# A change to a kernel

A Trainium2 kernel in Tile for eight cores. Each change is traced through the code before it is run; then its result is given, and at the end why.

## The inputs

From the reference program:

~~~python
kernel_name = 'mk_adaln_ffn_d1_seqx_r4_560e10'
~~~

The reference program's inputs, by name, type and shape, before any split over the cores:

~~~text
x: bfloat16 [16, 256, 256]
condB_zX: bfloat16 [16]
condB_zY: bfloat16 [16]
condB_zR: bfloat16 [16]
L0_ffn_ln1_w: bfloat16 [256]
L0_ffn_ln1_b: bfloat16 [256]
L0_ffn_in_proj_w: bfloat16 [768, 256]
L0_ffn_in_proj_b: bfloat16 [768]
L0_ffn_out_proj_w: bfloat16 [256, 256]
L0_ffn_out_proj_b: bfloat16 [256]
L0_ffn_ln2_w: bfloat16 [256]
L0_ffn_ln2_b: bfloat16 [256]
L0_ffn_router_w: bfloat16 [8, 256]
L0_ffn_w1: bfloat16 [8, 256, 512]
L0_ffn_w2: bfloat16 [8, 512, 256]
~~~

## The kernel

This version passes the check below.

~~~python
import concourse.bass as bass
from concourse import mybir
from concourse.libnrt import (
    PhysicalAddress,
    get_dma_mask_from_physical,
    logical_to_physical_core_id,
)
BF = mybir.dt.bfloat16
F32 = mybir.dt.float32
ACT = mybir.ActivationFunctionType
ALU = mybir.AluOpType
AX = mybir.AxisListType.X
NEG = -1.0e30
EPS = 1e-5
GT = 2
NG = 4 // GT
def bc(ap, axis, n):
    shape = list(ap.shape)
    shape[axis] = n
    return ap.broadcast_to(shape)
class InOrder:
    engine_order = True
    def __init__(self, tc, engine):
        self.tc, self.engine = tc, engine
    def __getattr__(self, name):
        call = getattr(self.engine, name)
        if not self.engine_order:
            return call
        return lambda *a, **k: self.tc.keep_in_program_order(call(*a, **k))
def input_shard_spec():
    return {}
def kernel(tc, ins, outs):
    nc = tc.nc
    x = ins["x"]
    out = outs[0]
    w = {k[len("L0_ffn_"):]: v for k, v in ins.items() if k.startswith("L0_ffn_")}
    pid = nc.sync.partition_id()
    V, A, T = InOrder(tc, nc.vector), InOrder(tc, nc.scalar), InOrder(tc, nc.tensor)
    with (
        tc.sbuf_pool(name="const", bufs=1) as cp,
        tc.sbuf_pool(name="work", bufs=2) as wp,
        tc.sbuf_pool(name="hmid", bufs=6) as hp,
        tc.psum_pool(name="acc", bufs=1) as ap_,
        tc.psum_pool(name="ps", bufs=4) as pp,
    ):
        xs = cp.tile([128, 4, 256], BF, name="xs")
        halo = cp.tile([128, 2, 256], BF, name="halo")
        z3 = cp.tile([128, 3], BF, name="z3")
        buf = nc.dram_tensor("gathered", [16, 256, 256], BF)
        vecs = cp.tile([10, 128], BF, name="vecs")
        vecs2 = cp.tile([4, 128], BF, name="vecs2")
        bo_row = cp.tile([1, 256], BF, name="bo_row")
        win = cp.tile([128, 6, 256], BF, name="win")
        wo = cp.tile([128, 2, 256], BF, name="wo")
        rw = cp.tile([8, 256], BF, name="rw")
        w1 = cp.tile([128, 8, 2, 512], BF, name="w1")
        w2 = cp.tile([128, 8, 4, 256], BF, name="w2")
        def mm(*a, **k):
            return T.matmul(*a, **k)
        zero = cp.tile([128, 512], BF, name="zero")
        V.memset(zero[:], 0.0)
        def warm(n, out):
            for _ in range(n):
                mm(out, lhsT=zero[:, 0:128], rhs=zero[:, 0 : out.shape[1]], start=True, stop=True, skip_group_check=True)
        warm(12, pp.tile([128, 512], F32, name="idle", tag="ps")[:])
        for i, k in enumerate(("condB_zX", "condB_zY", "condB_zR")):
            nc.scalar.dma_start(out=z3[:, i : i + 1], in_=bc(ins[k][:].unsqueeze(1), 1, 8).unsqueeze(2))
        nc.sync.dma_start(
            out=xs[:].rearrange("p t f -> p (t f)"),
            in_=x[:, bass.ds(pid * 32, 32), :].rearrange("s (b t) f -> s b (t f)", t=4),
        )
        nc.scalar.dma_start(out=win[:], in_=w["in_proj_w"][:, :].rearrange("(a p) f -> p a f", p=128))
        nc.scalar.preload_act_table(ACT.Exp)
        V.memset(halo[:], 0.0)
        why = "pid is in range(8): the row is 32 pid - 1 or 32 pid + 32, reflected at the two ends"
        lo = nc.s_assert_within(pid * 32 + (pid == 0) * 2 - 1, 1, 223, skip_runtime_bounds_check_because=why)
        hi = nc.s_assert_within(pid * 32 + 32 - (pid == 7) * 2, 32, 254, skip_runtime_bounds_check_because=why)
        nc.sync.dma_start(out=halo[0:128:8, 0, :], in_=x[:, bass.ds(lo, 1), :].rearrange("s o f -> s (o f)"))
        nc.sync.dma_start(out=halo[7:128:8, 1, :], in_=x[:, bass.ds(hi, 1), :].rearrange("s o f -> s (o f)"))
        nc.sync.dma_start(out=wo[:], in_=w["out_proj_w"][:, :].rearrange("(a p) f -> p a f", p=128))
        for e in range(8):
            nc.sync.dma_start(out=w1[:, e], in_=w["w1"][e].rearrange("(k p) f -> p k f", p=128))
            nc.sync.dma_start(out=w2[:, e], in_=w["w2"][e].rearrange("(p c) h -> p c h", c=4))
        def msk(name, shape, pattern, cm, base=0, fill_in=1.0, op=ALU.is_equal, fill=0.0, dt=BF):
            t = cp.tile(shape, dt, name=name)
            nc.gpsimd.memset(t[:], fill_in)
            nc.gpsimd.affine_select(
                out=t[:], in_=t[:], pattern=pattern, compare_op=op, fill=fill, base=base, channel_multiplier=cm
            )
            return t
        ident = msk("ident", [128, 128], [[-1, 128]], 1)
        mask8 = cp.tile([128, 8], F32, name="mask8")
        nc.gpsimd.memset(mask8[:], 1.0)
        nc.gpsimd.affine_select(
            out=mask8[:], in_=mask8[:], pattern=[[-16, 8]], compare_op=ALU.is_ge, fill=0.0, base=0, channel_multiplier=1
        )
        nc.gpsimd.affine_select(
            out=mask8[:], in_=mask8[:], pattern=[[16, 8]], compare_op=ALU.is_ge, fill=0.0, base=15,
            channel_multiplier=-1,
        )
        sqc = cp.tile([128, 8], F32, name="sqc")
        nc.gpsimd.iota(sqc[:], pattern=[[-16, 8]], base=0, channel_multiplier=1, allow_small_or_imprecise_dtypes=True)
        ski = cp.tile([128, 16], F32, name="ski")
        nc.gpsimd.iota(ski[:], pattern=[[1, 16]], base=0, channel_multiplier=0, allow_small_or_imprecise_dtypes=True)
        sdn = msk("sdn", [128, 128], [[-1, 128]], 1, base=1)
        nc.gpsimd.affine_select(
            out=sdn[:], in_=sdn[:], pattern=[[0, 16], [1, 8]], compare_op=ALU.not_equal, fill=0.0, base=0,
            channel_multiplier=0,
        )
        sup = msk("sup", [128, 128], [[-1, 128]], 1, base=-1)
        nc.gpsimd.affine_select(
            out=sup[:], in_=sup[:], pattern=[[0, 16], [1, 8]], compare_op=ALU.not_equal, fill=0.0, base=-7,
            channel_multiplier=0,
        )
        ones1 = cp.tile([1, 128], BF, name="ones1")
        nc.gpsimd.memset(ones1[:], 1.0)
        nhalf = cp.tile([128, 2], F32, name="nhalf")
        nc.gpsimd.memset(nhalf[:], -0.5)
        r = 0
        for k in ("ln1_w", "ln1_b", "in_proj_b"):
            n = w[k].shape[0] // 128
            nc.gpsimd.dma_start(out=vecs[r : r + n, :], in_=w[k][:].rearrange("(a p) -> a p", p=128))
            r += n
        r = 0
        for k in ("ln2_w", "ln2_b"):
            nc.gpsimd.dma_start(out=vecs2[r : r + 2, :], in_=w[k][:].rearrange("(a p) -> a p", p=128))
            r += 2
        nc.gpsimd.dma_start(out=bo_row[:], in_=w["out_proj_b"][:].unsqueeze(0))
        nc.gpsimd.dma_start(out=rw[:], in_=w["router_w"][:, :])
        sqv = cp.tile([128, 1], F32, name="sqv")
        sqm = cp.tile([128, 8], F32, name="sqm")
        V.tensor_tensor(out=sqm[:], in0=sqc[:], in1=mask8[:], op=ALU.mult)
        V.reduce_sum(out=sqv[:], in_=sqm[:], axis=AX)
        caus1 = cp.tile([128, 16], BF, name="caus1")
        V.tensor_scalar(
            out=caus1[:], in0=ski[:], scalar1=sqv[:], scalar2=NEG, op0=ALU.is_gt, op1=ALU.mult
        )
        caus = cp.tile([128, 32, 16], BF, name="caus")
        V.tensor_copy(out=caus[:], in_=bc(caus1[:].unsqueeze(1), 1, 32))
        x2 = cp.tile([128, 4, 256], BF, name="x2")
        for h in range(2):
            A.activation(out=x2[:, 2 * h : 2 * h + 2, :], in_=xs[:, 2 * h : 2 * h + 2, :], func=ACT.Square)
        z32 = cp.tile([128, 3], F32, name="z32")
        V.tensor_copy(out=z32[:], in_=z3[:])
        zx, zy, zr = z32[:, 0:1], z32[:, 1:2], z32[:, 2:3]
        def diag(name, src, col, neg=False):
            t = cp.tile([128, 128], BF, name=name)
            if neg:
                V.tensor_scalar(out=t[:], in0=src[:], scalar1=col, scalar2=-1.0, op0=ALU.mult, op1=ALU.mult)
            else:
                V.tensor_scalar(out=t[:], in0=src[:], scalar1=col, scalar2=None, op0=ALU.mult)
            return t
        dcv = cp.tile([128, 4], F32, name="dcv")
        dcb = cp.tile([128, 1], BF, name="dcb")
        dy = diag("dy", ident, zy)
        V.tensor_tensor(out=dcv[:, 0:1], in0=zx, in1=zy, op=ALU.add)
        sdz = diag("sdz", sdn, zy)
        V.scalar_tensor_tensor(
            out=dcv[:, 1:2], in0=dcv[:, 0:1], scalar=-2.0, in1=zr, op0=ALU.mult, op1=ALU.add
        )
        dx = diag("dx", ident, zx)
        V.tensor_copy(out=dcb[:], in_=dcv[:, 1:2])
        drn = diag("drn", ident, zr, neg=True)
        V.tensor_copy(out=dcv[:, 2:3], in_=dcb[:])
        suz = diag("suz", sup, zy)
        V.tensor_tensor(out=dcv[:, 3:4], in0=dcv[:, 1:2], in1=dcv[:, 2:3], op=ALU.subtract)
        dch = diag("dch", ident, dcv[:, 2:3])
        dcl = diag("dcl", ident, dcv[:, 3:4])
        cols = cp.tile([128, 10], F32, name="cols")
        cols2 = cp.tile([128, 4], F32, name="cols2")
        def columns(dst, src, n):
            vp = pp.tile([128, 16], BF, name="vp", tag="ps")
            T.transpose(vp[:, 0:n], src[:], ident[0:n, 0:n])
            return lambda: V.tensor_copy(out=dst[:], in_=vp[:, 0:n])
        def acc(o, l, r_, start=False):
            mm(o, lhsT=l, rhs=r_, start=start, stop=True, skip_group_check=True)
        wT = cp.tile([128, 2, 768], BF, name="wT")
        def transposed_weights(part):
            tps = []
            for kc in range(2):
                tp = pp.tile([128, 3, 128], BF, name="tp", tag="ps")
                for j in range(3):
                    a = part * 3 + j
                    T.transpose(tp[:, j, :], win[:, a, kc * 128 : kc * 128 + 128], ident[:])
                tps.append(tp)
            for kc in range(2):
                (V.tensor_copy if part else A.copy)(
                    out=wT[:, kc, part * 384 : part * 384 + 384], in_=tps[kc][:].rearrange("p j f -> p (j f)")
                )
        X = [ap_.tile([128, 256], F32, name=f"X{t}") for t in range(4)]
        def cond(t):
            Xn, xt = X[t], xs[:, t, :]
            below = (sdz, xs[:, 3, :]) if t == 0 else (dy, xs[:, t - 1, :])
            above = (suz, xs[:, 0, :]) if t == 3 else (dy, xs[:, t + 1, :])
            acc(Xn[:], below[0][:], below[1], start=True)
            acc(Xn[:], above[0][:], above[1])
            acc(Xn[:, 1:256], dx[:], xs[:, t, 0:255])
            acc(Xn[:, 0:255], dx[:], xs[:, t, 1:256])
            acc(Xn[:, 0:256:255], dx[:], xs[:, t, 1:255:253])
            acc(Xn[:], drn[:], x2[:, t, :])
            acc(Xn[:], dch[:], xt)
            acc(Xn[:], dcl[:], xt)
            if t == 0:
                acc(Xn[:], dy[:], halo[:, 0, :])
            if t == 3:
                acc(Xn[:], dy[:], halo[:, 1, :])
        def Xt(t):
            return X[t][:]
        N = GT * 128
        NB = GT * 8
        st_ = [dict() for _ in range(NG)]
        def norm_stats(g, name):
            st = wp.tile([128, GT, 6], F32, name=name + "st")
            mv = wp.tile([128, GT, 2], F32, name=name + "mv")
            rs = wp.tile([128, GT], F32, name=name + "rs")
            for t in range(GT):
                V.bn_stats(out=st[:, t, :], in_=Xt(g * GT + t))
                V.bn_aggr(out=mv[:, t, :], in_=st[:, t, :])
                V.tensor_scalar(out=rs[:, t : t + 1], in0=mv[:, t, 1:2], scalar1=EPS, scalar2=None, op0=ALU.add)
                nc.gpsimd.tensor_tensor(
                    out=rs[:, t : t + 1], in0=rs[:, t : t + 1], in1=nhalf[:, 0:1], op=ALU.pow
                )
            st_[g][name + "mv"], st_[g][name + "rs"] = mv, rs
        def norm_T(g, name):
            mv, rs = st_[g][name + "mv"], st_[g][name + "rs"]
            nm = wp.tile([128, 1], F32, name=name + "nm")
            hn = wp.tile([128, GT, 256], BF, name=name + "hn")
            V.scalar_tensor_tensor(
                out=nm[:], in0=mv[:, 0, 0:1], scalar=-1.0, in1=rs[:, 0:1], op0=ALU.mult, op1=ALU.mult
            )
            A.activation(
                out=hn[:, 0, :], in_=Xt(g * GT), func=ACT.Identity, scale=rs[:, 0:1], bias=nm[:]
            )
            for t in range(1, GT):
                V.tensor_scalar(
                    out=hn[:, t, :], in0=Xt(g * GT + t), scalar1=mv[:, t, 0:1], scalar2=rs[:, t : t + 1],
                    op0=ALU.subtract, op1=ALU.mult,
                )
            tp = [pp.tile([128, N], BF, name=name + "tp", tag="ps") for _ in range(2)]
            for t in range(GT):
                for kc in range(2):
                    T.transpose(
                        tp[kc][:, t * 128 : t * 128 + 128], hn[:, t, kc * 128 : kc * 128 + 128], ident[:]
                    )
            st_[g][name + "tp"] = tp
        def front_T(g):
            tp = st_[g]["atp"]
            hnT = wp.tile([128, 2, N], BF, name="hnT")
            for kc in range(2):
                o = hnT[:, kc, :].rearrange("p (t b s) -> p t b s", t=GT, b=8)
                i = tp[kc][:].rearrange("p (t s b) -> p t b s", t=GT, b=8)
                sc, bi = cols[:, kc : kc + 1], cols[:, 2 + kc : 3 + kc]
                if kc == 0 and g == 0:
                    A.activation(out=o, in_=i, func=ACT.Identity, scale=sc, bias=bi)
                else:
                    V.tensor_scalar(out=o, in0=i, scalar1=sc, scalar2=bi, op0=ALU.mult, op1=ALU.add)
            st_[g]["hnT"] = hnT
        def project(g, which, n=0):
            hnT = st_[g]["hnT"]
            if which < 2:
                o = wp.tile([128, 2, N], BF, name="qk"[which] + "T")
            else:
                o = wp.tile([128, NB, 2, 16], BF, name="vT")
            for hf in range(2):
                ps = pp.tile([128, N], F32, name="qkv", tag="ps")
                if hf == 0:
                    warm(n, ps[:])
                for kc in range(2):
                    o0 = which * 256 + hf * 128
                    mm(
                        ps[:], lhsT=wT[:, kc, o0 : o0 + 128], rhs=hnT[:, kc, :], start=(kc == 0), stop=(kc == 1),
                    )
                bias = cols[:, 4 + which * 2 + hf : 5 + which * 2 + hf]
                if which == 0 and hf == 1 and g == 0:
                    V.tensor_scalar(out=o[:, hf, :], in0=ps[:], scalar1=bias, scalar2=None, op0=ALU.add)
                elif which < 2:
                    A.activation(out=o[:, hf, :], in_=ps[:], func=ACT.Identity, bias=bias)
                else:
                    A.activation(
                        out=o[:, :, hf, :], in_=ps[:].rearrange("p (b s) -> p b s", s=16),
                        func=ACT.Identity, bias=bias,
                    )
            st_[g][("qT", "kT", "vT")[which]] = o
        def expand(dst, src, engines):
            later = []
            for h in range(8):
                o, m = dst[:, :, h, :], mask8[:, h : h + 1]
                if engines[h] == "v":
                    later.append(
                        lambda o=o, m=m: V.tensor_scalar(out=o, in0=src, scalar1=m, scalar2=None, op0=ALU.mult)
                    )
                elif engines[h] == "p":
                    nc.gpsimd.tensor_scalar(out=o, in0=src, scalar1=m, scalar2=None, op0=ALU.mult)
                else:
                    A.activation(out=o, in_=src, func=ACT.Copy, scale=m)
            return later
        def queries_x(g):
            qx = wp.tile([128, 2 * NB, 8, 16], BF, name="qx")
            st_[g]["qx"] = qx
            return expand(
                qx, st_[g]["qT"][:].rearrange("p f (b s) -> p (f b) s", s=16), "avvvvvvv" if g == 0 else "avvvvvpp"
            )
        def scores_mask(g, n):
            S = pp.tile([128, NB, 2, 16], F32, name="S", tag="ps")
            warm(n, S[:].rearrange("p b f k -> p (b f k)"))
            acc(S[:], ident[:], caus[:, 0 : 2 * NB, :].rearrange("p (b f) k -> p b f k", f=2), start=True)
            st_[g]["S"] = S
        def scores(g):
            qx, kT, S = st_[g]["qx"], st_[g]["kT"], st_[g]["S"]
            for b in range(NB):
                for hf in range(2):
                    acc(
                        S[:, b, hf, :], qx[:, hf * NB + b].rearrange("p h s -> p (h s)"),
                        kT[:, hf, b * 16 : b * 16 + 16],
                    )
            st_[g]["Sv"] = S[:].rearrange("p b f k -> p (b f) k")
        def values(g):
            vn = wp.tile([128, 2 * N], BF, name="vn")
            V.transpose(out=vn[:], in_=st_[g]["vT"][:].rearrange("p b f s -> p (b f s)"))
            st_[g]["vn"] = vn
        def values_x(g):
            vx = wp.tile([128, 2 * NB, 8, 16], BF, name="vx")
            st_[g]["vx"] = vx
            return expand(vx, st_[g]["vn"][:].rearrange("p (c d) -> p c d", d=16), "avvvappp" if g == 0 else "vvvvpppp")
        def less_max(g):
            Sv = st_[g]["Sv"]
            nmx = wp.tile([128, 2 * NB], BF, name="nmx")
            V.tensor_reduce(out=nmx[:], in_=Sv, axis=AX, op=ALU.max, negate=True)
            acc(Sv, ident[:], bc(nmx[:].unsqueeze(2), 2, 16))
        def exps(g):
            pe = wp.tile([128, 2 * NB, 16], BF, name="pe")
            A.activation(out=pe[:], in_=st_[g]["Sv"], func=ACT.Exp, scale=0.25)
            st_[g]["pe"] = pe
        def probs(g, between):
            pe = st_[g]["pe"]
            between = iter(between)
            sm = wp.tile([128, 2 * NB], F32, name="sm")
            V.reduce_sum(out=sm[:], in_=pe[:], axis=AX)
            next(between, int)()
            rc = wp.tile([128, 2 * NB], BF, name="rc")
            with nc.allow_low_precision("the probabilities are rounded to bf16 for the matmul"):
                V.reciprocal(out=rc[:], in_=sm[:])
            next(between, int)()
            pn = wp.tile([128, 2 * NB, 16], BF, name="pn")
            V.tensor_tensor(out=pn[:], in0=pe[:], in1=bc(rc[:].unsqueeze(2), 2, 16), op=ALU.mult)
            for f in between:
                f()
            pT = wp.tile([128, 2 * N], BF, name="pT")
            V.transpose(out=pT[:], in_=pn[:].rearrange("p c k -> p (c k)"))
            st_[g]["pT"] = pT
        def attend(g, n=0):
            pT, vx = st_[g]["pT"], st_[g]["vx"]
            po = [pp.tile([128, N], F32, name="po", tag="ps") for _ in range(2)]
            warm(n, po[0][:])
            for hp_ in range(2):
                for b in range(NB):
                    c0 = b * 32 + hp_ * 16
                    acc(
                        po[hp_][:, b * 16 : b * 16 + 16], vx[:, b * 2 + hp_].rearrange("p h d -> p (h d)"),
                        pT[:, c0 : c0 + 16], start=(b == 0),
                    )
            aT = wp.tile([128, 2, N], BF, name="aT")
            for hp_ in range(2):
                o = aT[:, hp_, :].rearrange("p (t s b) -> p t b s", t=GT, b=8)
                i = po[hp_][:].rearrange("p (t b s) -> p t b s", t=GT, b=8)
                if hp_ == 0:
                    A.copy(out=o, in_=i)
                else:
                    V.tensor_copy(out=o, in_=i)
            st_[g]["aT"] = aT
        def out_proj(g):
            aT = st_[g]["aT"]
            for t in range(GT):
                for hp_ in range(2):
                    acc(Xt(g * GT + t), aT[:, hp_, t * 128 : t * 128 + 128], woT[:, hp_, :])
                acc(Xt(g * GT + t), ones1[:], bo_row[:])
        def ffn_T(g):
            tp = st_[g]["ftp"]
            hT = cp.tile([128, 2, N], BF, name=f"h2T{g}")
            for kc in range(2):
                sc, bi = cols2[:, kc : kc + 1], cols2[:, 2 + kc : 3 + kc]
                if kc == 0 and g:
                    A.activation(out=hT[:, kc, :], in_=tp[kc][:], func=ACT.Identity, scale=sc, bias=bi)
                else:
                    V.tensor_scalar(
                        out=hT[:, kc, :], in0=tp[kc][:], scalar1=sc, scalar2=bi, op0=ALU.mult, op1=ALU.add
                    )
            st_[g]["hT"] = hT
        def route(g, between=(), ahead=None):
            between = iter(between)
            hT = st_[g]["hT"]
            lg = pp.tile([128, GT, 8], F32, name="lg", tag="ps")
            for t in range(GT):
                for kc in range(2):
                    mm(
                        lg[:, t, :], lhsT=hT[:, kc, t * 128 : t * 128 + 128], rhs=rT[:, kc, :],
                        start=(t == 0 and kc == 0), stop=(kc == 1), skip_group_check=True,
                    )
            top = wp.tile([128, GT, 8], F32, name="top")
            ld = wp.tile([128, GT, 8], F32, name="ld")
            ge = wp.tile([128, GT, 8], F32, name="ge")
            for t in range(GT):
                V.max(out=top[:, t, :], in_=lg[:, t, :])
            V.tensor_tensor(out=ld[:], in0=lg[:], in1=bc(top[:, :, 0:1], 2, 8), op=ALU.subtract)
            if ahead:
                ahead()
            th = wp.tile([128, GT, 8], F32, name="th")
            A.activation(out=th[:], in_=ld[:], func=ACT.Tanh, scale=0.5)
            V.tensor_tensor(out=ge[:], in0=lg[:], in1=bc(top[:, :, 1:2], 2, 8), op=ALU.is_ge)
            de = wp.tile([128, GT, 8], F32, name="de")
            next(between, int)()
            V.tensor_scalar(out=de[:], in0=th[:], scalar1=-1.0, scalar2=1.0, op0=ALU.mult, op1=ALU.add)
            next(between, int)()
            V.reciprocal(out=de[:], in_=de[:])
            ex = wp.tile([128, GT, 8], F32, name="ex")
            V.scalar_tensor_tensor(
                out=ex[:], in0=th[:], scalar=1.0, in1=de[:], op0=ALU.add, op1=ALU.mult
            )
            es = wp.tile([128, GT], F32, name="es")
            next(between, int)()
            V.reduce_sum(out=es[:], in_=ex[:], axis=AX)
            er = wp.tile([128, GT], F32, name="er")
            next(between, int)()
            V.reciprocal(out=er[:], in_=es[:])
            V.tensor_tensor(out=ge[:], in0=ge[:], in1=ex[:], op=ALU.mult)
            gt = cp.tile([128, GT, 8], F32, name=f"gt{g}")
            V.tensor_tensor(out=gt[:], in0=ge[:], in1=bc(er[:].unsqueeze(2), 2, 8), op=ALU.mult)
            st_[g]["gt"] = gt
        def ffn(t):
            g, tt = divmod(t, GT)
            cols_ = slice(tt * 128, tt * 128 + 128)
            hms = {}
            def first(e):
                hT = st_[g]["hT"]
                ps = pp.tile([128, 4, 128], F32, name="w1p", tag="ps")
                for fc in range(4):
                    for kc in range(2):
                        mm(
                            ps[:, fc, :], lhsT=w1[:, e, kc, :].rearrange("p (m c) -> p c m", c=4)[:, fc, :],
                            rhs=hT[:, kc, cols_], start=(fc == 0 and kc == 0), stop=(kc == 1),
                            skip_group_check=True,
                        )
                hm = hp.tile([128, 4, 128], BF, name="hm")
                A.activation(out=hm[:], in_=ps[:], func=ACT.Gelu)
                hms[e] = hm
            def second(e):
                y, gt = X[g * GT + e % 2], st_[g]["gt"]
                for fc in range(4):
                    acc(y[:], hms[e][:, fc, :], w2[:, e, fc, :], start=(fc == 0))
                V.scalar_tensor_tensor(
                    out=mine[t][:] if e == 7 else xr[t][:], in0=y[:], scalar=gt[:, tt, e : e + 1], in1=xr[t][:],
                    op0=ALU.mult, op1=ALU.add,
                )
            ahead = 2
            for e in range(ahead):
                first(e)
                yield
            for e in range(8):
                if e + ahead < 8:
                    first(e + ahead)
                second(e)
                yield
        xr = [cp.tile([128, 256], F32, name=f"xr{t}") for t in range(4)]
        mine = [cp.tile([128, 256], BF, name=f"mine{t}") for t in range(4)]
        def residual(g):
            for t in reversed(range(g * GT, g * GT + GT)):
                V.tensor_tensor(out=xr[t][:], in0=Xt(t), in1=xs[:, t, :], op=ALU.add)
        def tile_rows(d, t):
            return d.rearrange("s (rb t) f -> t (s rb) f", t=4)[t]
        def emit(cc, t):
            land = lands[t]
            recv = cc.sems[t]
            for arm in tc.SwitchCoreId([mybir.EngineType.Pool, mybir.EngineType.SP], n=256):
                rank = arm.logical % 8
                first = arm.logical - rank
                def phys(lg):
                    return logical_to_physical_core_id(lg, arm.node_id_4, trn_type="TRN2")
                home = phys(first)
                to = PhysicalAddress.from_phys(home, node_id=arm.node_id_4)
                cc.remote_dma(
                    buf[:, rank * 32 : rank * 32 + 32, :].rearrange("s (b t) f -> t s b f", t=4)[t],
                    mine[t][:], remote_sem=recv, pid=to.pnc, routing_id=to.rid,
                    dma_engine_mask=get_dma_mask_from_physical(arm.pa.phys, home),
                )
                if rank == 0:
                    total = sum(
                        get_dma_mask_from_physical(phys(first + r), home).bit_count() for r in range(8)
                    )
                    cc.wait_inc(recv, total, acquire=[land])
                    nc.sync.dma_start(out=tile_rows(out[:, :, :], t), in_=land)
        cond(0)
        cond(1)
        transposed_weights(0)
        norm_stats(0, "a")
        cols_copy = columns(cols, vecs, 10)
        cols_copy()
        transposed_weights(1)
        cond(2)
        norm_T(0, "a")
        cond(3)
        front_T(0)
        project(0, 0)
        norm_stats(1, "a")
        for f in queries_x(0):
            f()
        project(0, 1)
        project(0, 2)
        scores_mask(0, 4)
        columns(cols2, vecs2, 4)()
        wop = cp.tile([128, 2, 2, 128], BF, name="wop")
        for a in range(2):
            for hpar in range(2):
                nc.gpsimd.tensor_copy(
                    out=wop[:, a, hpar, :].rearrange("o (g hf d) -> o g hf d", g=4, hf=2),
                    in_=wo[:, a, :].rearrange("o (hf g q d) -> o q g hf d", hf=2, g=4, q=2)[:, hpar],
                )
        woT = cp.tile([128, 2, 256], BF, name="woT")
        tp = pp.tile([128, 2, 256], BF, name="tp", tag="ps")
        for hpar in range(2):
            for a in range(2):
                T.transpose(tp[:, hpar, a * 128 : a * 128 + 128], wop[:, a, hpar, :], ident[:])
        A.copy(out=woT[:], in_=tp[:])
        rT = cp.tile([128, 2, 8], BF, name="rT")
        tp = pp.tile([128, 2, 8], BF, name="tp", tag="ps")
        for kc in range(2):
            T.transpose(tp[:, kc, :], rw[:, kc * 128 : kc * 128 + 128], ident[0:8, 0:8])
        A.copy(out=rT[:], in_=tp[:])
        scores(0)
        values(0)
        norm_T(1, "a")
        less_max(0)
        vx0 = values_x(0)
        exps(0)
        front_T(1)
        project(1, 0, 6)
        project(1, 1)
        probs(0, vx0)
        qx1 = queries_x(1)
        project(1, 2)
        for f in qx1[:4]:
            f()
        attend(0, 6)
        scores_mask(1, 2)
        for f in qx1[4:]:
            f()
        out_proj(0)
        scores(1)
        norm_stats(0, "f")
        less_max(1)
        norm_T(0, "f")
        residual(0)
        exps(1)
        tc.keep_in_program_order(nc.scalar.preload_act_table(ACT.Gelu))
        ffn_T(0)
        values(1)
        def ffn_group(g):
            for t in range(g * GT, g * GT + GT):
                yield from ffn(t)
                emit(cc, t)
        def run(it, n=100):
            for _ in range(n):
                if next(it, it) is it:
                    break
        it = ffn_group(0)
        def step():
            run(it, 1)
        vx1 = values_x(1)
        route(0, vx1, step)
        step()
        step()
        step()
        probs(1, [step, step])
        V.engine_order = A.engine_order = T.engine_order = False
        lands = [tile_rows(buf[:, :, :], t) for t in range(4)]
        with tc.collective(replica_groups=[list(range(8))], shared_outs=lands, sems=4) as cc:
            step()
            attend(1)
            step()
            out_proj(1)
            step()
            norm_stats(1, "f")
            step()
            norm_T(1, "f")
            residual(1)
            step()
            ffn_T(1)
            step()
            route(1)
            run(it)
            run(ffn_group(1))
~~~

## The check

Each version is built for the chip and then run in the instruction-level simulator with its race detector on. The run must end, and the outputs must be finite and agree with the reference within bounds. A version can fail by a data race, a semaphore race, a deadlock, NaN or inf, wrong values, a read of memory that it has not written, or a refusal by the build. The simulator fills memory that was never written with NaN and refuses most reads of bytes that still belong to an earlier tile. Tile gives a tile its slot at its first write; tiles of one tag take their slots in the order in which the code first writes them, while other ready work may be reordered; a deadlock over slots is found when the kernel is built. The race detector takes semaphore waits and drains, with what follows from them, as order. Queue order serves between TensorE's matmuls and transposes, except in the row-tile case below; on another engine it does not order a compute instruction's write after an earlier compute instruction's read, whatever the distance. It also counts as data races, when nothing orders them, two engines on one PSUM bank and 32-partition quadrant, reads included; two matmuls from different row tiles of one tiling mode into one bank and quadrant; and two Pool instructions in which different Q7 cores both read or both write the same 16 partitions, the cores being counted from each operand's start partition. A wait on an engine's compute instruction covers its earlier compute instructions. Most reads of SBUF or PSUM bytes last written under another tensor's name are refused, padding included.

## Change 1, to the kernel above

~~~diff
--- before.py
+++ after.py
@@ -1,3 +1,4 @@
+import itertools
 import concourse.bass as bass
 from concourse import mybir
 from concourse.libnrt import (
@@ -12,8 +13,7 @@
 AX = mybir.AxisListType.X
 NEG = -1.0e30
 EPS = 1e-5
-GT = 2
-NG = 4 // GT
+GROUPS = ((0,), (1,), (2, 3))
 def bc(ap, axis, n):
     shape = list(ap.shape)
     shape[axis] = n
@@ -184,37 +184,38 @@
                     T.transpose(tp[:, j, :], win[:, a, kc * 128 : kc * 128 + 128], ident[:])
                 tps.append(tp)
             for kc in range(2):
-                (V.tensor_copy if part else A.copy)(
+                (V.tensor_copy if part and kc else A.copy)(
                     out=wT[:, kc, part * 384 : part * 384 + 384], in_=tps[kc][:].rearrange("p j f -> p (j f)")
                 )
-        X = [ap_.tile([128, 256], F32, name=f"X{t}") for t in range(4)]
+        X = [ap_.tile([128, 1, 256], F32, name=f"X{t}") for t in range(2)]
+        X.append(ap_.tile([128, 2, 256], F32, name="X23"))
+        Y = ap_.tile([128, 256], F32, name="Y")
+        def Xt(t):
+            return X[min(t, 2)][:, max(t - 2, 0), :]
         def cond(t):
-            Xn, xt = X[t], xs[:, t, :]
+            Xn, xt = Xt(t), xs[:, t, :]
             below = (sdz, xs[:, 3, :]) if t == 0 else (dy, xs[:, t - 1, :])
             above = (suz, xs[:, 0, :]) if t == 3 else (dy, xs[:, t + 1, :])
-            acc(Xn[:], below[0][:], below[1], start=True)
-            acc(Xn[:], above[0][:], above[1])
+            acc(Xn, below[0][:], below[1], start=True)
+            acc(Xn, above[0][:], above[1])
             acc(Xn[:, 1:256], dx[:], xs[:, t, 0:255])
             acc(Xn[:, 0:255], dx[:], xs[:, t, 1:256])
             acc(Xn[:, 0:256:255], dx[:], xs[:, t, 1:255:253])
-            acc(Xn[:], drn[:], x2[:, t, :])
-            acc(Xn[:], dch[:], xt)
-            acc(Xn[:], dcl[:], xt)
+            acc(Xn, drn[:], x2[:, t, :])
+            acc(Xn, dch[:], xt)
+            acc(Xn, dcl[:], xt)
             if t == 0:
-                acc(Xn[:], dy[:], halo[:, 0, :])
+                acc(Xn, dy[:], halo[:, 0, :])
             if t == 3:
-                acc(Xn[:], dy[:], halo[:, 1, :])
-        def Xt(t):
-            return X[t][:]
-        N = GT * 128
-        NB = GT * 8
-        st_ = [dict() for _ in range(NG)]
+                acc(Xn, dy[:], halo[:, 1, :])
+        st_ = [dict() for _ in GROUPS]
         def norm_stats(g, name):
-            st = wp.tile([128, GT, 6], F32, name=name + "st")
-            mv = wp.tile([128, GT, 2], F32, name=name + "mv")
-            rs = wp.tile([128, GT], F32, name=name + "rs")
+            GT = len(GROUPS[g])
+            st = wp.tile([128, GT, 6], F32, name=name + "st" + str(GT))
+            mv = wp.tile([128, GT, 2], F32, name=name + "mv" + str(GT))
+            rs = wp.tile([128, GT], F32, name=name + "rs" + str(GT))
             for t in range(GT):
-                V.bn_stats(out=st[:, t, :], in_=Xt(g * GT + t))
+                V.bn_stats(out=st[:, t, :], in_=Xt(GROUPS[g][t]))
                 V.bn_aggr(out=mv[:, t, :], in_=st[:, t, :])
                 V.tensor_scalar(out=rs[:, t : t + 1], in0=mv[:, t, 1:2], scalar1=EPS, scalar2=None, op0=ALU.add)
                 nc.gpsimd.tensor_tensor(
@@ -222,18 +223,21 @@
                 )
             st_[g][name + "mv"], st_[g][name + "rs"] = mv, rs
         def norm_T(g, name):
+            GT = len(GROUPS[g])
+            N = GT * 128
             mv, rs = st_[g][name + "mv"], st_[g][name + "rs"]
-            nm = wp.tile([128, 1], F32, name=name + "nm")
-            hn = wp.tile([128, GT, 256], BF, name=name + "hn")
-            V.scalar_tensor_tensor(
-                out=nm[:], in0=mv[:, 0, 0:1], scalar=-1.0, in1=rs[:, 0:1], op0=ALU.mult, op1=ALU.mult
-            )
-            A.activation(
-                out=hn[:, 0, :], in_=Xt(g * GT), func=ACT.Identity, scale=rs[:, 0:1], bias=nm[:]
-            )
-            for t in range(1, GT):
+            hn = wp.tile([128, GT, 256], BF, name=f"{name}hn{GT}")
+            if GT > 1:
+                nm = wp.tile([128, 1], F32, name=name + "nm")
+                V.scalar_tensor_tensor(
+                    out=nm[:], in0=mv[:, 0, 0:1], scalar=-1.0, in1=rs[:, 0:1], op0=ALU.mult, op1=ALU.mult
+                )
+                A.activation(
+                    out=hn[:, 0, :], in_=Xt(GROUPS[g][0]), func=ACT.Identity, scale=rs[:, 0:1], bias=nm[:]
+                )
+            for t in range(GT - 1, GT):
                 V.tensor_scalar(
-                    out=hn[:, t, :], in0=Xt(g * GT + t), scalar1=mv[:, t, 0:1], scalar2=rs[:, t : t + 1],
+                    out=hn[:, t, :], in0=Xt(GROUPS[g][t]), scalar1=mv[:, t, 0:1], scalar2=rs[:, t : t + 1],
                     op0=ALU.subtract, op1=ALU.mult,
                 )
             tp = [pp.tile([128, N], BF, name=name + "tp", tag="ps") for _ in range(2)]
@@ -244,8 +248,10 @@
                     )
             st_[g][name + "tp"] = tp
         def front_T(g):
+            GT = len(GROUPS[g])
+            N = GT * 128
             tp = st_[g]["atp"]
-            hnT = wp.tile([128, 2, N], BF, name="hnT")
+            hnT = wp.tile([128, 2, N], BF, name=f"hnT{GT}")
             for kc in range(2):
                 o = hnT[:, kc, :].rearrange("p (t b s) -> p t b s", t=GT, b=8)
                 i = tp[kc][:].rearrange("p (t s b) -> p t b s", t=GT, b=8)
@@ -256,11 +262,13 @@
                     V.tensor_scalar(out=o, in0=i, scalar1=sc, scalar2=bi, op0=ALU.mult, op1=ALU.add)
             st_[g]["hnT"] = hnT
         def project(g, which, n=0):
+            GT = len(GROUPS[g])
+            N, NB = GT * 128, GT * 8
             hnT = st_[g]["hnT"]
             if which < 2:
-                o = wp.tile([128, 2, N], BF, name="qk"[which] + "T")
+                o = wp.tile([128, 2, N], BF, name="qk"[which] + "T" + str(GT))
             else:
-                o = wp.tile([128, NB, 2, 16], BF, name="vT")
+                o = wp.tile([128, NB, 2, 16], BF, name=f"vT{GT}")
             for hf in range(2):
                 ps = pp.tile([128, N], F32, name="qkv", tag="ps")
                 if hf == 0:
@@ -295,17 +303,23 @@
                     A.activation(out=o, in_=src, func=ACT.Copy, scale=m)
             return later
         def queries_x(g):
-            qx = wp.tile([128, 2 * NB, 8, 16], BF, name="qx")
+            GT = len(GROUPS[g])
+            NB = GT * 8
+            qx = wp.tile([128, 2 * NB, 8, 16], BF, name=f"qx{GT}")
             st_[g]["qx"] = qx
             return expand(
-                qx, st_[g]["qT"][:].rearrange("p f (b s) -> p (f b) s", s=16), "avvvvvvv" if g == 0 else "avvvvvpp"
+                qx, st_[g]["qT"][:].rearrange("p f (b s) -> p (f b) s", s=16), ("avvvvvvv", "avvvvvpp", "avvvvvpp")[g]
             )
         def scores_mask(g, n):
+            GT = len(GROUPS[g])
+            NB = GT * 8
             S = pp.tile([128, NB, 2, 16], F32, name="S", tag="ps")
             warm(n, S[:].rearrange("p b f k -> p (b f k)"))
             acc(S[:], ident[:], caus[:, 0 : 2 * NB, :].rearrange("p (b f) k -> p b f k", f=2), start=True)
             st_[g]["S"] = S
         def scores(g):
+            GT = len(GROUPS[g])
+            NB = GT * 8
             qx, kT, S = st_[g]["qx"], st_[g]["kT"], st_[g]["S"]
             for b in range(NB):
                 for hf in range(2):
@@ -315,40 +329,52 @@
                     )
             st_[g]["Sv"] = S[:].rearrange("p b f k -> p (b f) k")
         def values(g):
-            vn = wp.tile([128, 2 * N], BF, name="vn")
+            GT = len(GROUPS[g])
+            N = GT * 128
+            vn = wp.tile([128, 2 * N], BF, name=f"vn{GT}")
             V.transpose(out=vn[:], in_=st_[g]["vT"][:].rearrange("p b f s -> p (b f s)"))
             st_[g]["vn"] = vn
         def values_x(g):
-            vx = wp.tile([128, 2 * NB, 8, 16], BF, name="vx")
+            GT = len(GROUPS[g])
+            NB = GT * 8
+            vx = wp.tile([128, 2 * NB, 8, 16], BF, name=f"vx{GT}")
             st_[g]["vx"] = vx
-            return expand(vx, st_[g]["vn"][:].rearrange("p (c d) -> p c d", d=16), "avvvappp" if g == 0 else "vvvvpppp")
+            return expand(vx, st_[g]["vn"][:].rearrange("p (c d) -> p c d", d=16), ("avvvavpp", "vvvvvvpp", "vvvvvvpp")[g])
         def less_max(g):
+            GT = len(GROUPS[g])
+            NB = GT * 8
             Sv = st_[g]["Sv"]
-            nmx = wp.tile([128, 2 * NB], BF, name="nmx")
+            nmx = wp.tile([128, 2 * NB], BF, name=f"nmx{GT}")
             V.tensor_reduce(out=nmx[:], in_=Sv, axis=AX, op=ALU.max, negate=True)
             acc(Sv, ident[:], bc(nmx[:].unsqueeze(2), 2, 16))
         def exps(g):
-            pe = wp.tile([128, 2 * NB, 16], BF, name="pe")
+            GT = len(GROUPS[g])
+            NB = GT * 8
+            pe = wp.tile([128, 2 * NB, 16], BF, name=f"pe{GT}")
             A.activation(out=pe[:], in_=st_[g]["Sv"], func=ACT.Exp, scale=0.25)
             st_[g]["pe"] = pe
         def probs(g, between):
+            GT = len(GROUPS[g])
+            N, NB = GT * 128, GT * 8
             pe = st_[g]["pe"]
             between = iter(between)
-            sm = wp.tile([128, 2 * NB], F32, name="sm")
+            sm = wp.tile([128, 2 * NB], F32, name=f"sm{GT}")
             V.reduce_sum(out=sm[:], in_=pe[:], axis=AX)
             next(between, int)()
-            rc = wp.tile([128, 2 * NB], BF, name="rc")
+            rc = wp.tile([128, 2 * NB], BF, name=f"rc{GT}")
             with nc.allow_low_precision("the probabilities are rounded to bf16 for the matmul"):
                 V.reciprocal(out=rc[:], in_=sm[:])
             next(between, int)()
-            pn = wp.tile([128, 2 * NB, 16], BF, name="pn")
+            pn = wp.tile([128, 2 * NB, 16], BF, name=f"pn{GT}")
             V.tensor_tensor(out=pn[:], in0=pe[:], in1=bc(rc[:].unsqueeze(2), 2, 16), op=ALU.mult)
             for f in between:
                 f()
-            pT = wp.tile([128, 2 * N], BF, name="pT")
+            pT = wp.tile([128, 2 * N], BF, name=f"pT{GT}")
             V.transpose(out=pT[:], in_=pn[:].rearrange("p c k -> p (c k)"))
             st_[g]["pT"] = pT
         def attend(g, n=0):
+            GT = len(GROUPS[g])
+            N, NB = GT * 128, GT * 8
             pT, vx = st_[g]["pT"], st_[g]["vx"]
             po = [pp.tile([128, N], F32, name="po", tag="ps") for _ in range(2)]
             warm(n, po[0][:])
@@ -359,7 +385,7 @@
                         po[hp_][:, b * 16 : b * 16 + 16], vx[:, b * 2 + hp_].rearrange("p h d -> p (h d)"),
                         pT[:, c0 : c0 + 16], start=(b == 0),
                     )
-            aT = wp.tile([128, 2, N], BF, name="aT")
+            aT = wp.tile([128, 2, N], BF, name=f"aT{GT}")
             for hp_ in range(2):
                 o = aT[:, hp_, :].rearrange("p (t s b) -> p t b s", t=GT, b=8)
                 i = po[hp_][:].rearrange("p (t b s) -> p t b s", t=GT, b=8)
@@ -369,12 +395,15 @@
                     V.tensor_copy(out=o, in_=i)
             st_[g]["aT"] = aT
         def out_proj(g):
+            GT = len(GROUPS[g])
             aT = st_[g]["aT"]
             for t in range(GT):
                 for hp_ in range(2):
-                    acc(Xt(g * GT + t), aT[:, hp_, t * 128 : t * 128 + 128], woT[:, hp_, :])
-                acc(Xt(g * GT + t), ones1[:], bo_row[:])
+                    acc(Xt(GROUPS[g][t]), aT[:, hp_, t * 128 : t * 128 + 128], woT[:, hp_, :])
+                acc(Xt(GROUPS[g][t]), ones1[:], bo_row[:])
         def ffn_T(g):
+            GT = len(GROUPS[g])
+            N = GT * 128
             tp = st_[g]["ftp"]
             hT = cp.tile([128, 2, N], BF, name=f"h2T{g}")
             for kc in range(2):
@@ -387,6 +416,7 @@
                     )
             st_[g]["hT"] = hT
         def route(g, between=(), ahead=None):
+            GT = len(GROUPS[g])
             between = iter(between)
             hT = st_[g]["hT"]
             lg = pp.tile([128, GT, 8], F32, name="lg", tag="ps")
@@ -396,30 +426,30 @@
                         lg[:, t, :], lhsT=hT[:, kc, t * 128 : t * 128 + 128], rhs=rT[:, kc, :],
                         start=(t == 0 and kc == 0), stop=(kc == 1), skip_group_check=True,
                     )
-            top = wp.tile([128, GT, 8], F32, name="top")
-            ld = wp.tile([128, GT, 8], F32, name="ld")
-            ge = wp.tile([128, GT, 8], F32, name="ge")
+            top = wp.tile([128, GT, 8], F32, name=f"top{GT}")
+            ld = wp.tile([128, GT, 8], F32, name=f"ld{GT}")
+            ge = wp.tile([128, GT, 8], F32, name=f"ge{GT}")
             for t in range(GT):
                 V.max(out=top[:, t, :], in_=lg[:, t, :])
             V.tensor_tensor(out=ld[:], in0=lg[:], in1=bc(top[:, :, 0:1], 2, 8), op=ALU.subtract)
             if ahead:
                 ahead()
-            th = wp.tile([128, GT, 8], F32, name="th")
+            th = wp.tile([128, GT, 8], F32, name=f"th{GT}")
             A.activation(out=th[:], in_=ld[:], func=ACT.Tanh, scale=0.5)
             V.tensor_tensor(out=ge[:], in0=lg[:], in1=bc(top[:, :, 1:2], 2, 8), op=ALU.is_ge)
-            de = wp.tile([128, GT, 8], F32, name="de")
+            de = wp.tile([128, GT, 8], F32, name=f"de{GT}")
             next(between, int)()
             V.tensor_scalar(out=de[:], in0=th[:], scalar1=-1.0, scalar2=1.0, op0=ALU.mult, op1=ALU.add)
             next(between, int)()
             V.reciprocal(out=de[:], in_=de[:])
-            ex = wp.tile([128, GT, 8], F32, name="ex")
+            ex = wp.tile([128, GT, 8], F32, name=f"ex{GT}")
             V.scalar_tensor_tensor(
                 out=ex[:], in0=th[:], scalar=1.0, in1=de[:], op0=ALU.add, op1=ALU.mult
             )
-            es = wp.tile([128, GT], F32, name="es")
+            es = wp.tile([128, GT], F32, name=f"es{GT}")
             next(between, int)()
             V.reduce_sum(out=es[:], in_=ex[:], axis=AX)
-            er = wp.tile([128, GT], F32, name="er")
+            er = wp.tile([128, GT], F32, name=f"er{GT}")
             next(between, int)()
             V.reciprocal(out=er[:], in_=es[:])
             V.tensor_tensor(out=ge[:], in0=ge[:], in1=ex[:], op=ALU.mult)
@@ -427,7 +457,7 @@
             V.tensor_tensor(out=gt[:], in0=ge[:], in1=bc(er[:].unsqueeze(2), 2, 8), op=ALU.mult)
             st_[g]["gt"] = gt
         def ffn(t):
-            g, tt = divmod(t, GT)
+            g, tt = min(t, 2), max(t - 2, 0)
             cols_ = slice(tt * 128, tt * 128 + 128)
             hms = {}
             def first(e):
@@ -444,14 +474,14 @@
                 A.activation(out=hm[:], in_=ps[:], func=ACT.Gelu)
                 hms[e] = hm
             def second(e):
-                y, gt = X[g * GT + e % 2], st_[g]["gt"]
+                y, gt = Y[:] if e % 2 else X[0][:, 0, :], st_[g]["gt"]
                 for fc in range(4):
-                    acc(y[:], hms[e][:, fc, :], w2[:, e, fc, :], start=(fc == 0))
+                    acc(y, hms[e][:, fc, :], w2[:, e, fc, :], start=(fc == 0))
                 V.scalar_tensor_tensor(
-                    out=mine[t][:] if e == 7 else xr[t][:], in0=y[:], scalar=gt[:, tt, e : e + 1], in1=xr[t][:],
+                    out=mine[t][:] if e == 7 else xr[t][:], in0=y, scalar=gt[:, tt, e : e + 1], in1=xr[t][:],
                     op0=ALU.mult, op1=ALU.add,
                 )
-            ahead = 2
+            ahead = 5 if t == 1 else 2
             for e in range(ahead):
                 first(e)
                 yield
@@ -463,7 +493,7 @@
         xr = [cp.tile([128, 256], F32, name=f"xr{t}") for t in range(4)]
         mine = [cp.tile([128, 256], BF, name=f"mine{t}") for t in range(4)]
         def residual(g):
-            for t in reversed(range(g * GT, g * GT + GT)):
+            for t in reversed(GROUPS[g]):
                 V.tensor_tensor(out=xr[t][:], in0=Xt(t), in1=xs[:, t, :], op=ALU.add)
         def tile_rows(d, t):
             return d.rearrange("s (rb t) f -> t (s rb) f", t=4)[t]
@@ -488,24 +518,31 @@
                     )
                     cc.wait_inc(recv, total, acquire=[land])
                     nc.sync.dma_start(out=tile_rows(out[:, :, :], t), in_=land)
+        def table(f):
+            tc.keep_in_program_order(nc.scalar.preload_act_table(f))
         cond(0)
+        norm_stats(0, "a")
+        transposed_weights(0)
         cond(1)
-        transposed_weights(0)
-        norm_stats(0, "a")
-        cols_copy = columns(cols, vecs, 10)
-        cols_copy()
+        norm_T(0, "a")
+        columns(cols, vecs, 10)()
         transposed_weights(1)
-        cond(2)
-        norm_T(0, "a")
-        cond(3)
         front_T(0)
         project(0, 0)
         norm_stats(1, "a")
+        project(0, 1)
         for f in queries_x(0):
             f()
-        project(0, 1)
         project(0, 2)
-        scores_mask(0, 4)
+        cond(2)
+        scores_mask(0, 0)
+        scores(0)
+        values(0)
+        norm_T(1, "a")
+        less_max(0)
+        vx0 = values_x(0)
+        exps(0)
+        cond(3)
         columns(cols2, vecs2, 4)()
         wop = cp.tile([128, 2, 2, 128], BF, name="wop")
         for a in range(2):
@@ -525,24 +562,18 @@
         for kc in range(2):
             T.transpose(tp[:, kc, :], rw[:, kc * 128 : kc * 128 + 128], ident[0:8, 0:8])
         A.copy(out=rT[:], in_=tp[:])
-        scores(0)
-        values(0)
-        norm_T(1, "a")
-        less_max(0)
-        vx0 = values_x(0)
-        exps(0)
         front_T(1)
-        project(1, 0, 6)
+        project(1, 0)
+        probs(0, vx0)
         project(1, 1)
-        probs(0, vx0)
         qx1 = queries_x(1)
         project(1, 2)
-        for f in qx1[:4]:
+        for f in qx1[:3]:
             f()
-        attend(0, 6)
-        scores_mask(1, 2)
-        for f in qx1[4:]:
+        attend(0, 2)
+        for f in qx1[3:]:
             f()
+        scores_mask(1, 0)
         out_proj(0)
         scores(1)
         norm_stats(0, "f")
@@ -550,41 +581,71 @@
         norm_T(0, "f")
         residual(0)
         exps(1)
-        tc.keep_in_program_order(nc.scalar.preload_act_table(ACT.Gelu))
+        table(ACT.Gelu)
         ffn_T(0)
         values(1)
         def ffn_group(g):
-            for t in range(g * GT, g * GT + GT):
+            for t in GROUPS[g]:
                 yield from ffn(t)
                 emit(cc, t)
         def run(it, n=100):
             for _ in range(n):
                 if next(it, it) is it:
                     break
-        it = ffn_group(0)
+        lands = [tile_rows(buf[:, :, :], t) for t in range(4)]
+        it = itertools.chain(ffn_group(0), ffn_group(1))
         def step():
             run(it, 1)
         vx1 = values_x(1)
         route(0, vx1, step)
         step()
         step()
+        probs(1, [step, step])
+        norm_stats(2, "a")
         step()
-        probs(1, [step, step])
-        V.engine_order = A.engine_order = T.engine_order = False
-        lands = [tile_rows(buf[:, :, :], t) for t in range(4)]
+        attend(1)
+        norm_T(2, "a")
+        step()
+        out_proj(1)
+        norm_stats(1, "f")
+        front_T(2)
+        project(2, 0)
+        step()
+        norm_T(1, "f")
+        residual(1)
+        project(2, 1)
+        qx2 = queries_x(2)
         with tc.collective(replica_groups=[list(range(8))], shared_outs=lands, sems=4) as cc:
             step()
-            attend(1)
-            step()
-            out_proj(1)
-            step()
-            norm_stats(1, "f")
-            step()
-            norm_T(1, "f")
-            residual(1)
-            step()
             ffn_T(1)
+            for f in qx2:
+                f()
+            project(2, 2)
+            scores_mask(2, 0)
             step()
             route(1)
+            scores(2)
+            run(it, 5)
+            less_max(2)
+            table(ACT.Exp)
+            exps(2)
+            table(ACT.Gelu)
+            values(2)
+            vx2 = values_x(2)
+            step()
+            probs(2, vx2)
+            step()
+            attend(2)
+            step()
+            out_proj(2)
+            norm_stats(2, "f")
+            step()
+            step()
+            norm_T(2, "f")
+            residual(2)
+            step()
+            ffn_T(2)
+            step()
+            route(2)
             run(it)
-            run(ffn_group(1))
+            run(ffn_group(2))
~~~

### Trace

1. The diff, hunk by hunk.
 - `GT`/`NG` become `GROUPS = ((0,), (1,), (2, 3))`.
 - The `wT` copies for part 1, kc 0 move to ScalarE.
 - `X` becomes X0, X1, one `X23` of [128, 2, 256] F32, plus `Y`. `Xt(t)` and `cond` follow.
 - Every stage takes its sizes from its own group, and work tags gain a GT suffix.
 - `norm_T` uses ScalarE only for two-tile groups.
 - The engine strings in `values_x` change per group.
 - `ffn` indexes by `min(t, 2)`, `second` writes X0 or Y, and `ahead` is 5 for t == 1.
 - `residual` iterates `GROUPS[g]`, and `table` wraps the table preload.
 - The main sequence is reordered. `it` chains groups 0 and 1, and the line clearing `engine_order` is removed.

2. PSUM space. X0 and X1 hold 1 KiB each, padded to a bank. X23 holds 2 × 256 × 4 = 2048 B, exactly one bank. Y takes one more. Four banks here and `ps` with `bufs=4` make 8, which fits.

3. Which engines make the `wT` copies? `A.copy` reads PSUM and writes SBUF in bf16, which is legal for ScalarE. Both halves of each part are still written before `project`. Closed.

4. Do the two accumulations in X23 disturb each other? `cond(2)` opens with `acc(Xn, below[0][:], below[1], start=True)` on columns 0-255 of the bank, and nine more adds at most set and use its bits. `cond(3)` later opens with `start=True` on columns 256-511. The Trainium skill's PSUM page says such a first matmul clears the written-bits of the whole 2 KiB bank over the quadrants written, leaving the data. So tile 2's data stays while its bits are now clear. `norm_stats(2, "a")` still reads correct data. `out_proj(2)` then issues `acc(Xt(2), aT[:, 0, 0:128], woT[:, 0, :])` without start. With the bit clear, it overwrites the conditioned value rather than adding. `residual(2)` would give tile 2 the attention output plus `xs`, without the conditioning sum. That is a wrong value on every schedule. It is late, near the end of the run.

5. Does the generator reach `emit(cc, 0)` before `cc` exists? ffn(0) yields 2 + 8 = 10 times. Steps before the `with`: one as `ahead` in `route(0)`, two after it, two in `probs(1)`, one after `norm_stats(2)`, one after `norm_T(2)`, one after `project(2, 0)`, so 8. Inside, steps 9 and 10 finish ffn(0). The eleventh `next`, in `run(it, 5)`, calls `emit(cc, 0)` within the collective. Closed.

6. Is group 1's `hT`/`gt` ready for ffn(1)? `run(it, 5)` follows `ffn_T(1)` and `route(1)`, and issues first(0) to first(4). The next step issues first(5) and second(0): six live `hm` tiles against `bufs=6`. It fits exactly, and second(0) frees one before first(6).

7. Do `ps` slots cycle? In the first stretch `norm_T(0, "a")` holds two, `vp` one, then two `tp` tiles come. The second `tp` needs `vp` freed by `cols_copy`'s equivalent, which is already earlier on VectorE, so it proceeds. Later S(1) plus two `ftp` tiles make three, and `exps(1)` and `ffn_T(0)` release them before `route(0)` takes more. During `project(2, *)` two `ftp` tiles are held and two slots rotate among `qkv` and `w1p`, whose readers come in order. No cycle is visible.

8. Does every deferred head expansion get issued? `expand` appends a lambda for each "v" and issues "a" and "p" at once; a returned lambda writes nothing until called.
 - Group 0 queries: "avvvvvvv" gives 7, all run by `for f in queries_x(0)`.
 - Group 1 queries: "avvvvvpp" gives 5, run as `qx1[:3]` and `qx1[3:]`.
 - Group 2 queries: 5, run by `for f in qx2`.
 - Group 0 values: "avvvavpp" has v at heads 1, 2, 3, 5, so 4. `probs(0, vx0)` calls two with `next`, then drains the rest with `for f in between`.
 - Group 2 values: "vvvvvvpp" gives 6. `probs(2, vx2)` calls two and drains four.
 - Group 1 values: "vvvvvvpp" gives 6 (heads 0-5), passed as `route(0, vx1, step)`.

9. How many does `route` call? Its `next(between, int)()` lines stand after `de` is made, after the `tensor_scalar` on `de`, after `es`, and after `er`: four. There is no drain loop; after `er` come the reciprocal, two multiplies and `st_[g]["gt"] = gt`. The old string "vvvvpppp" made exactly 4 lambdas, which agrees. Now calls 1 to 4 write heads 0 to 3, and heads 4 and 5 are dropped. `vx1` is not used again: `probs(1, [step, step])` gets only steps.

10. Who else writes those bytes? The group 1 tile is `vx = wp.tile([128, 2 * NB, 8, 16], BF, name="vx1")` with NB = 8, shape [128, 16, 8, 16]. Pool work writes heads 6 and 7, VectorE heads 0-3. Within each 128-column row c, columns 64-95 have no writer under this tile. `attend(1)` then loads `vx[:, b * 2 + hp_].rearrange("p h d -> p (h d)")`, all 128 columns, as the stationary operand, for b = 0 hp_ = 0 already. It runs straight after the step following `norm_stats(2, "a")`.

11. What do those bytes hold? Tag `vx1` has two slots. If group 1 takes the second, the columns were never written and hold NaN. If it takes the slot group 0 has left, they belong to the earlier tile and the read is refused. Either way the read is of unwritten bytes of this tile, and no schedule avoids it.

12. Ranking. The read in `attend(1)` is certain and comes well before `out_proj(2)`, whose lost bits in X23 are a certain but later wrong value. The forecast is a read of memory not written, met at the first matmul of `attend(1)`; it might instead be reported as NaN, if the unwritten columns are simply multiplied through.

Verdict before the run: it reads memory that it has not written, or goes out of bounds (chance of passing: 2 in 100).

### Result

The version read memory that it had not written, or went out of bounds.

~~~text
concourse.bass_interp.WorkerFailure: Worker process crashed during simulation: 1 (exit code 1), 2 (exit code 1), 3 (exit code 1), 4 (exit code 1), 5 (exit code 1), 6 (exit code 1), 7 (exit code 1), 8 (exit code 1)
Worker 1 raised RuntimeError: Attempt to read data for sbuf tensor vx1_534 (id: 90) accessed memory that's partially uninitialized
(The other workers' errors are in this exception's `raised`, and on stderr.)
~~~

## Trying a fix

Steps 8 to 11 found it: `vx1_534` is group 1's `vx` tile; `route` runs four of six lambdas, leaving heads 4 and 5 unwritten for `attend(1)`. `route` must drain `between`. Step 4's separate bit clearing in X23 is cured by starting only `cond(2)` there.

~~~diff
--- before.py
+++ after.py
@@ -197,5 +197,5 @@
             below = (sdz, xs[:, 3, :]) if t == 0 else (dy, xs[:, t - 1, :])
             above = (suz, xs[:, 0, :]) if t == 3 else (dy, xs[:, t + 1, :])
-            acc(Xn, below[0][:], below[1], start=True)
+            acc(Xn, below[0][:], below[1], start=(t < 3))
             acc(Xn, above[0][:], above[1])
             acc(Xn[:, 1:256], dx[:], xs[:, t, 0:255])
@@ -457,4 +457,6 @@
             V.tensor_tensor(out=gt[:], in0=ge[:], in1=bc(er[:].unsqueeze(2), 2, 8), op=ALU.mult)
             st_[g]["gt"] = gt
+            for f in between:
+                f()
         def ffn(t):
             g, tt = min(t, 2), max(t - 2, 0)
~~~

The drain writes heads 4 and 5 before `attend(1)`. `cond(2)` clears the X23 bits, so the first matmul of `cond(3)` overwrites its own columns and keeps tile 2's bits, and `out_proj(2)` adds to both. In code order at most four `ps` slots and six `hm` tiles are live. The remaining risk is a third fault in the untested latter half, such as a race. Chance of passing: 88 in 100.

The patched version passed the check.

The run confirms that both hunks together pass; neither was tested alone, and the patched version was not run on a chip. The patch cures both faults by giving heads 4 and 5 their writers and keeping tile 2's written-bits, and keeps the regrouping. On the in-order VectorE the two late writes follow the gate work. Appending the leftover lambdas to the list for `probs(1, ...)`, also before `attend(1)`, would serve too.

## Why change 1 failed

A lambda from `expand` writes only when called; that rule comes from the code. Before the change, the string "vvvvpppp" returned four lambdas for the four `next(between, int)()` lines of `route`, so no drain was needed. On a chip the same two head blocks would hold stale bytes and enter the attention sums, so the code shows harm there too (not run).

The second fault would show only in `out_proj(2)`, which the failing run never reached, and it rests on the PSUM page's rule: a first matmul clears written-bits over the whole bank in its quadrants, and a later matmul without the flag overwrites where the bit is clear. Before the change each tile had its own padded bank, so no `cond` call could clear another tile's bits.

The trace in hindsight. The forecast before the first run was right. Steps 8 and 9 decided it. Step 11's alternative of never-written columns fits the message, and step 12's hedge that it might be reported as NaN is settled: the read was refused.

Step 4, "nine more adds at most": `cond(2)` makes eight matmuls, so seven follow the first. Its finding stands by the PSUM page's clearing rule, though the failing run stopped before `out_proj(2)`.

Step 7, "During `project(2, *)` two `ftp` tiles are held": only `project(2, 1)` lies between `norm_T(1, "f")` and `ffn_T(1)`. The patched version's pass bears out that no slot deadlock follows.

To carry over. When a change alters how many deferred writers a helper returns, count them against the calls that the consumer makes and look for a loop that drains the rest before the tile is read.
